# Two-layer conditioned attention with top-two mixture-of-experts blocks

A Trainium2 kernel in raw Bass, and a series of changes to it. Each change is traced through the code, then its result is given.

The kernel carries 8 batches of 128 tokens, features on the 128 partitions, through two layers, each an attention stage followed by a top-two choice among 8 experts. One block holds five engine programs: the sync engine loads and stores, the tensor engine multiplies into eight PSUM banks, Activation evacuates banks and computes `Exp`, `Ln` and `Gelu`, the vector engine reduces, splits and normalises, and the Pool engine splits expert weights and accumulates. In the first attention loop, scores for row group `r` use `bank[3 + r]`, the weighted values use `bank[7]` and the softmax sums use `bank[0]`, one batch after another. All order between engines is written by hand as semaphore increments and waits. Within the vector engine, `link` increments `dve_chain` and waits for it.

## The inputs

The reference program's inputs, by name, type and shape:

~~~text
x: float32 [8, 128, 128]
cond_512: float32 [8, 64]
L0_cond_W_dec: float32 [64, 3870]
L0_cond_b_dec: float32 [3870]
L0_cond_V: float32 [30, 128]
L0_ffn_q_w: float32 [128, 128]
L0_ffn_q_b: float32 [128]
L0_ffn_k_w: float32 [128, 64]
L0_ffn_k_b: float32 [64]
L0_ffn_v_w: float32 [128, 64]
L0_ffn_v_b: float32 [64]
L0_ffn_o_w: float32 [128, 128]
L0_ffn_o_b: float32 [128]
L0_ffn_router_w: float32 [128, 8]
L0_ffn_router_b: float32 [8]
L0_ffn_w1: float32 [8, 128, 256]
L0_ffn_b1: float32 [8, 256]
L0_ffn_w2: float32 [8, 256, 128]
L0_ffn_b2: float32 [8, 128]
L1_cond_k_aff_w: float32 [128, 64]
L1_cond_k_aff_b: float32 [128]
L1_cond_k_w: float32 [128, 128]
L1_cond_k_b: float32 [128]
L1_cond_o_aff_w: float32 [128, 64]
L1_cond_o_aff_b: float32 [128]
L1_cond_o_w: float32 [128, 128]
L1_cond_o_b: float32 [128]
L1_ffn_router_w: float32 [8, 128]
L1_ffn_w1: float32 [8, 128, 512]
L1_ffn_w2: float32 [8, 512, 128]
~~~

## The kernel

This version passes the check below. Parts that the changes do not touch are left out, as marked.

~~~python
from contextlib import ExitStack
import concourse.bass as bass
from concourse import mybir
BATCH, SEQ, D = 8, 128, 128
TOK = BATCH * SEQ
HALF = 512
HALVES = TOK // HALF
PER_HALF = HALF // SEQ
COND = 64
RANK = 30
HEADS, KPH = 16, 4
GROUPS = HEADS // 4
E = 8
CHUNKS = (256 // 128, 512 // 128)
H1, D1 = 16, D // 16
NEAR = H1 // 2 + 1
MOE_SCALE = 0.3
DEMOD_EPS = 1e-8
TOP_EPS = 1e-8
F32 = mybir.dt.float32
FR = mybir.dt.float32r
F16 = mybir.dt.float16
ALU = mybir.AluOpType
ACT = mybir.ActivationFunctionType
AX = mybir.AxisListType
def columns(*fields):
    at, found = 0, {}
    for name, width in fields:
        found[name] = (at, at + width)
        at += width
    return found, at
COND_AT, COND_W = columns(("wdec", RANK * D), ("ubias", 128), ("cond", BATCH), ("kaff", D), ("oaff", D))
QKV = 3 * HEADS * KPH
PROJ_AT, PROJ_W = columns(("vt", 128), ("w", QKV), ("bias", QKV), ("one", 1), ("mq", 1), ("mk", 1), ("vrep", 128))
CONST_AT, CONST_W = columns(
    ("ident", 128), ("wk", D), ("wk_t", D), ("wo_t", D), ("kb", D), ("ow", GROUPS * D), ("rw0", E), ("rw1", E),
    ("rb", BATCH * E), ("rank", BATCH * E), ("b1", E * CHUNKS[0]), ("ob0", 1), ("ob1", 1))
JOBS = [(layer, e, half) for layer in range(2) for e in range(E) for half in range(HALVES)]
CHUNK_LIST = [(j, fc) for j, (layer, _, _) in enumerate(JOBS) for fc in range(CHUNKS[layer])]
FIRST_CHUNK = {j: c for c, (j, fc) in enumerate(CHUNK_LIST) if fc == 0}
END_CHUNK = {j: c + 1 for c, (j, fc) in enumerate(CHUNK_LIST)}
JOBS_PER_LAYER = E * HALVES
WARM_UP = 14
LAG = 2
def program(nc, cond_pack, proj_pack, x_t, const_pack, sel_pack, w_layer0, w_layer1, out):
    with ExitStack() as ctx:
        def sb(name, shape, dt=F32):
            return ctx.enter_context(nc.sbuf_tensor(name, shape, dt))
        def sem(name):
            return ctx.enter_context(nc.semaphore(name))
        bank = [ctx.enter_context(nc.psum_tensor(f"bank{i}", [128, 512], F32)) for i in range(8)]
        early = sb("early", [128, COND_W])
        condp = early[0:COND + 1, :]
        ao = early[:, 0:GROUPS * TOK].rearrange("p (g n) -> p g n", g=GROUPS)
        projp = sb("projp", [128, PROJ_W])
        g = sb("g", [128, 3, 512])
# ... lines 57 to 61 left out
        def C(name):
            a, b = CONST_AT[name]
            return const[:, a:b]
        def PP(name):
            a, b = PROJ_AT[name]
            return projp[:, a:b]
        def CP(name):
            a, b = COND_AT[name]
            return condp[:, a:b]
# ... lines 71 to 102 left out
        parts = sb("parts", [128, BATCH, 2 * E], FR)
        comb_t = sb("comb_t", [16, HALVES, HALF], FR)
        style = sb("style", [128, 2, BATCH])
        style2 = sb("style2", [128, 2, BATCH])
        wsq = sb("wsq", [128, 2, D])
        demod = sb("demod", [128, 2, BATCH])
        wmod = sb("wmod", [128, BATCH, D])
        kx2 = val[:, 0:4, :].rearrange("p a b -> p (a b)").rearrange("p (b c) -> p b c", b=BATCH)
        gram = val[:, 4:6, :].rearrange("p t (s h) -> p t s h", s=H1)
        amat = val[:, 6:8, :].rearrange("p i (t s h) -> p i t s h", t=2, s=H1)
        dots = early[:, 0:2 * NEAR * D]
        att_t = early[:, 2 * NEAR * D:2 * NEAR * D + 2 * SEQ].rearrange("p (i c) -> p i c", i=2)
        diag = probs[:, 0, 0:2, :].rearrange("p a b -> p (a b)").rearrange("p (b c) -> p b c", b=BATCH)
        prod = probs[:, :, :, :].rearrange("p i a b -> p i (a b)")
        small = sb("small", [128, 2, 2, 2, H1])
        def view(t, first, dims):
            a = t[:, ...] if not isinstance(t, bass.AP) else t
            return bass.AP(tensor=a.tensor, offset=a.offset + first, ap=[list(a.ap[0]), *[list(x) for x in dims]])
        ld_proj, ld_cond, ld_x, ld_const = sem("ld_proj"), sem("ld_cond"), sem("ld_x"), sem("ld_const")
        ld_w = [sem("ld_w_even"), sem("ld_w_odd")]
        stored = sem("stored")
        zeros_made, consts_made = sem("zeros_made"), sem("consts_made")
        wstack_mm, wstack_done = sem("wstack_mm"), sem("wstack_done")
        u_mm, u_done = sem("u_mm"), sem("u_done")
        demod_mm, demod_read, diag_done = sem("demod_mm"), sem("demod_read"), sem("diag_done")
        wmod_mm, wmod_done, wsq_done, val_clear = sem("wmod_mm"), sem("wmod_done"), sem("wsq_done"), sem("val_clear")
        t_mm, t_hi, t_done = sem("t_mm"), sem("t_hi"), sem("t_done")
        proj_mm, k_hi, k_done, v_done, hs_done = sem("proj_mm"), sem("k_hi"), sem("k_done"), sem("v_done"), sem("hs_done")
        q_mm, q_hi, s1_mm, mx_done = sem("q_mm"), sem("q_hi"), sem("s1_mm"), sem("mx_done")
        negm_mm, q_done, s2_mm, exp_done = sem("negm_mm"), sem("q_done"), sem("s2_mm"), sem("exp_done")
        av_mm, log_done, inv_done, ao_done = sem("av_mm"), sem("log_done"), sem("inv_done"), sem("ao_done")
        mo_mm, mo_done, mo_split = sem("mo_mm"), sem("mo_done"), sem("mo_split")
        rt_mm, rt_sub, rt_exp, parts_done = sem("rt_mm"), sem("rt_sub"), sem("rt_exp"), sem("parts_done")
        parts_tr, comb_done, b2_mm, acc_init = sem("parts_tr"), sem("comb_done"), sem("b2_mm"), sem("acc_init")
        w_done, h_mm, gelu_done, hi_done, lo_done, y_mm = (
            sem("w_done"), sem("h_mm"), sem("gelu_done"), sem("hi_done"), sem("lo_done"), sem("y_mm"))
        cb_mm, cb_read, weighted_done, acc_done, x1_done = (
            sem("cb_mm"), sem("cb_read"), sem("weighted_done"), sem("acc_done"), sem("x1_done"))
        kx_dup = sem("kx_dup")
        kx_mm, kx_done, sub_done, soft_exp, a_done, prod_near, prod_far = (
            sem("kx_mm"), sem("kx_done"), sem("sub_done"), sem("soft_exp"), sem("a_done"), sem("prod_near"), sem("prod_far"))
        att_mm, att_read = sem("att_mm"), sem("att_read")
        out_done, mo_tile, mo_tile_read, acc_zero = sem("out_done"), sem("mo_tile"), sem("mo_tile_read"), sem("acc_zero")
        dve_chain, pool_chain = sem("dve_chain"), sem("pool_chain")
        block = ctx.enter_context(nc.Block())
        def weight_slot(k):
            return 512 * (k % 6) if k < E else 1024 * ((k - E + 1) % 3)
        def slot_free(k):
            if k < E:
                return k - 6 if k >= 6 else None
            return {0: 3, 1: 5, 2: 7}.get(k - E, k - 3)
        UNITS = [(kind, half, i) for half in range(HALVES)
                 for kind, n in (("k", GROUPS), ("v", half), ("hs", 1)) for i in range(n)]
        PROJ_BANKS = [3, 4, 5, 6, 7]
        def unit_free(u):
            kind = UNITS[u][0]
            n = sum(1 for x in UNITS[:u + 1] if x[0] == kind)
            return {"k": k_done, "v": v_done, "hs": hs_done}[kind], n
        @block.sync
        def _(sp):
            sp.dma_start(condp, cond_pack[:]).then_inc(ld_cond, 16)
            sp.dma_start(projp[:], proj_pack[:]).then_inc(ld_proj, 16)
            sp.dma_start(xT[:], x_t[:]).then_inc(ld_x, 16)
            sp.dma_start(const[:], const_pack[:]).then_inc(ld_const, 16)
            sp.dma_start(selp[:], sel_pack[:]).then_inc(ld_const, 16)
            for k in range(2 * E):
                if k >= 2:
                    sp.wait_ge(w_done, k - 1)
                layer, e = divmod(k, E)
                w = (w_layer0, w_layer1)[layer]
                width = 2 * CHUNKS[layer] * 128
                sp.dma_start(raw[:, k % 2, 0:width], w[:, e, :]).then_inc(ld_w[k % 2], 16)
            for half in range(HALVES):
                sp.wait_ge(out_done, half + 1)
                sp.dma_start(out[:, half * HALF:(half + 1) * HALF],
                             xhs[:, half * HALF:(half + 1) * HALF]).then_inc(stored, 16)
            sp.wait_ge(stored, 16 * HALVES)
        @block.tensor
        def _(pe):
            def mm(dst, lhs, rhs, start=True, stop=True, **kw):
                return nc.tensor.matmul(dst, lhs, rhs, start=start, stop=stop, **kw)
            pe.wait_ge(zeros_made, 1)
            for _ in range(WARM_UP):
                mm(bank[7][:], negm[:, 0, 0, :], negm[:, 0, :, :].rearrange("p g t -> p (g t)"))
            pe.wait_ge(ld_cond, 16)
            cond = CP("cond")
            a = COND_AT["wdec"][0]
            for k in range(RANK):
                mm(bank[0][:, 8 * k:8 * k + 8], condp[:, a + D * k:a + D * (k + 1)], cond)
            mm(bank[0][:, 240:248], CP("ubias"), cond)
            mm(bank[0][:, 248:256], CP("kaff"), cond)
            mm(bank[0][:, 256:264], CP("oaff"), cond).then_inc(u_mm, 1)
            pe.wait_ge(ld_proj, 16)
# ... lines 196 to 198 left out
            for b in range(BATCH):
                m = mm(bank[1 + b // PER_HALF][:, SEQ * (b % PER_HALF):SEQ * (b % PER_HALF + 1)],
                       urep[:, b, :, :].rearrange("p a b -> p (a b)"), xT[:, SEQ * b:SEQ * (b + 1)])
                if b % PER_HALF == PER_HALF - 1:
                    m.then_inc(t_mm, 1)
            pe.wait_ge(wstack_done, 1)
# ... lines 205 to 219 left out
            def queries(b):
                if b >= 2:
                    pe.wait_ge(q_done, b - 1)
                for G in range(GROUPS):
                    m = mm(bank[1 + b % 2][:, 128 * G:128 * (G + 1)], wst[:, 0, 128 * G:128 * (G + 1)],
                           ts[:, SEQ * b:SEQ * (b + 1)], start=G == 0, stop=False, skip_group_check=True)
                m.then_inc(q_mm, 1)
            def first_scores(b, r):
                if b >= 1:
                    pe.wait_ge(exp_done, 4 * (b - 1) + r + 1)
                rows = slice(32 * r, 32 * r + 8)
                for G in range(GROUPS):
                    m = mm(bank[3 + r][:, 128 * G:128 * (G + 1)], hi16[rows, b % 2, 128 * G:128 * (G + 1)],
                           kop[rows, G, SEQ * b:SEQ * (b + 1)], tile_position=(32 * r, 0))
                m.then_inc(s1_mm, 1)
            queries(0)
            for u in range(len(UNITS) - len(PROJ_BANKS), len(UNITS)):
                pe.wait_ge(*unit_free(u))
            pe.wait_ge(q_hi, 1)
            for r in range(4):
                first_scores(0, r)
            def minus_max(b):
                pe.wait_ge(mx_done, 4 * (b + 1))
                for G in range(GROUPS):
                    m = mm(bank[1 + b % 2][:, 128 * G:128 * (G + 1)], negm[:, b % 2, G, :], ident16[:],
                           start=False, stop=G == GROUPS - 1, skip_group_check=True)
                m.then_inc(negm_mm, 1)
            def sums(b, G):
                cols = slice(128 * G, 128 * (G + 1))
                for r in range(4):
                    h = 4 * G + r
                    mm(bank[7][32 * r:32 * r + 32, cols], val[:, b, 32 * h:32 * h + 32],
                       probs[:, b % 2, r, cols], tile_position=(0, 32 * r))
                for r in range(4):
                    m = mm(bank[0][32 * r:32 * r + 32, cols], ones32[:],
                           probs[:, b % 2, r, cols], tile_position=(0, 32 * r))
                if G == GROUPS - 1:
                    m.then_inc(av_mm, 1)
            def output_projection(half):
                pe.wait_ge(ao_done, PER_HALF * (half + 1))
                for G in range(GROUPS):
                    a = CONST_AT["ow"][0] + D * G
                    m = mm(bank[1 + half][:], const[:, a:a + D], ao[:, G, half * HALF:(half + 1) * HALF],
                           start=G == 0, stop=G == GROUPS - 1)
                m.then_inc(mo_mm, 1)
            minus_max(0)
            for b in range(BATCH):
                if b + 1 < BATCH:
                    queries(b + 1)
                pe.wait_ge(q_done, b + 1)
                for r in range(4):
                    rows = slice(32 * r, 32 * r + 32)
                    for G in range(GROUPS):
                        m = mm(bank[3 + r][:, 128 * G:128 * (G + 1)], kop[rows, G, SEQ * b:SEQ * (b + 1)],
                               qop[rows, b % 2, 128 * G:128 * (G + 1)], tile_position=(32 * r, 0))
                    m.then_inc(s2_mm, 1)
                if b + 1 < BATCH:
                    pe.wait_ge(q_hi, b + 2)
                if b + 1 < BATCH:
                    for r in range(4):
                        first_scores(b + 1, r)
                if b >= 1:
                    pe.wait_ge(ao_done, b)
                else:
                    pe.wait_ge(v_done, 1)
                pe.wait_ge(exp_done, 4 * (b + 1))
                sums(b, 0)
                sums(b, 1)
                sums(b, 2)
                if b + 1 < BATCH:
                    minus_max(b + 1)
                else:
                    output_projection(0)
                sums(b, 3)
            output_projection(1)
            pe.wait_ge(wsq_done, 2)
            for w in range(2):
                m = mm(bank[3][:, 8 * w:8 * w + 8], wsq[:, w, :], style2[:, w, :])
            m.then_inc(demod_mm, 1)
            def route(layer):
                for half in range(HALVES):
                    if layer == 0:
                        pe.wait_ge(mo_done, half + 1)
                    else:
                        pe.wait_ge(mo_tile_read, PER_HALF * (half + 1))
                    if layer == 0 and half == 0:
                        pe.wait_ge(ao_done, BATCH)
                    for t in range(half * PER_HALF, (half + 1) * PER_HALF):
                        m = mm(bank[0][:, E * t:E * (t + 1)], mo[:, SEQ * t:SEQ * (t + 1)], C(f"rw{layer}"))
                m.then_inc(rt_mm, 1)
                if layer == 0:
                    pe.wait_ge(diag_done, 1)
                    for b in range(BATCH):
                        m = mm(bank[5 + b // PER_HALF][:, SEQ * (b % PER_HALF):SEQ * (b % PER_HALF + 1)],
                               C("wk"), diag[:, b, :])
                    m.then_inc(wmod_mm, 1)
                pe.wait_ge(parts_done, layer + 1)
                for half in range(HALVES):
                    for t in range(PER_HALF):
                        m = nc.tensor.transpose(bank[(0, 7)[half]][0:16, 128 * t:128 * (t + 1)],
                                                parts[:, half * PER_HALF + t, :].bitcast(F32), C("ident"))
                    m.then_inc(parts_tr, 1)
                if layer == 0:
                    for half in range(HALVES):
                        pe.wait_ge(comb_done, half + 1)
                        mm(bank[(0, 7)[half]][:], selp[:, E * 128:], comb_t[:, half, :].bitcast(F32)).then_inc(b2_mm, 1)
            def slots(k, first, count):
                base = weight_slot(k) + 128 * first
                return slice(base, base + 128 * count)
            def first_product(c):
                j, fc = CHUNK_LIST[c]
                layer, e, half = JOBS[j]
                k = layer * E + e
                if fc == 0:
                    if j >= 2:
                        pe.wait_ge(cb_read, j - 1)
                    mm(bank[5 + j % 2][:], sel[:, 128 * e:128 * (e + 1)], comb_t[:, half, :]).then_inc(cb_mm, 1)
                    pe.wait_ge(w_done, k + 1)
                if c >= 3:
                    pe.wait_ge(gelu_done, c - 2)
                tokens = slice(half * HALF, (half + 1) * HALF)
                at = slots(k, fc, 1)
                dst = bank[1 + c % 3][:]
                if layer == 0 and c < 2:
                    pe.wait_ge(mo_done, HALVES)
                mm(dst, w_hi[:, at], mo_hi[:, tokens], stop=False)
                mm(dst, w_hi[:, at], mo_lo[:, tokens], start=False, stop=False)
                mm(dst, w_lo[:, at], mo_hi[:, tokens], start=False).then_inc(h_mm, 1)
# ... lines 348 to 355 left out
                at = slots(k, n + fc, 1)
                dst = bank[(4, 7)[j % 2]][:]
                mm(dst, w_hi[:, at], g_hi[:, c % 3, :], start=fc == 0, stop=False)
                mm(dst, w_hi[:, at], g_lo[:, c % 3, :], start=False, stop=False)
                mm(dst, w_lo[:, at], g_hi[:, c % 3, :], start=False, stop=fc == n - 1).then_inc(y_mm, 1)
            def experts(layer):
                first, end = FIRST_CHUNK[layer * JOBS_PER_LAYER], END_CHUNK[(layer + 1) * JOBS_PER_LAYER - 1]
                pe.wait_ge(mo_split, HALVES * (layer + 1))
                pe.wait_ge(comb_done, HALVES * (layer + 1))
                pe.wait_ge(wmod_done, 1)
                for c in range(first, end + LAG):
                    if c < end:
                        first_product(c)
                    if c - LAG >= first:
                        second_product(c - LAG)
            route(0)
            experts(0)
            for half in range(HALVES):
                pe.wait_ge(x1_done, half + 1)
                if half == 0:
                    pe.wait_ge(wmod_done, 1)
                for b in range(half * PER_HALF, (half + 1) * PER_HALF):
                    m = mm(bank[1 + half][:, SEQ * (b % PER_HALF):SEQ * (b % PER_HALF + 1)],
                           x1[:, SEQ * b:SEQ * (b + 1)], wmod[:, b, :])
                m.then_inc(kx_mm, 1)
            def output(b):
                pe.wait_ge(att_read, b + 1)
                if b >= 2:
                    pe.wait_ge(mo_tile_read, b - 1)
                mm(bank[5 + b % 2][:, 0:SEQ], C("wo_t"), att_t[:, b % 2, :]).then_inc(mo_tile, 1)
            for b in range(BATCH):
                if b >= 2:
                    pe.wait_ge(att_read, b - 1)
                pe.wait_ge(prod_near, b + 1)
                for s in range(H1):
                    if s == NEAR:
                        pe.wait_ge(prod_far, b + 1)
                    m = mm(bank[3 + b % 2][:, 0:128], prod[:, b % 2, 128 * s:128 * (s + 1)], C("ident"),
                           start=s == 0, stop=s == H1 - 1)
# ... lines 395 to 401 left out
        def _(act):
            def activate(dst, src, func, **kw):
                return nc.scalar.activation(dst, src, func, **kw)
            for b in range(BATCH):
                if b % PER_HALF == 0:
                    act.wait_ge(t_mm, b // PER_HALF + 1)
                activate(ts[:, SEQ * b:SEQ * (b + 1)],
                         bank[1 + b // PER_HALF][:, SEQ * (b % PER_HALF):SEQ * (b % PER_HALF + 1)],
                         ACT.Identity, bias=ubias[:, b:b + 1]).then_inc(t_hi, 1)
            nk = 0
            for u, (kind, half, i) in enumerate(UNITS):
# ... lines 413 to 416 left out
                if kind == "k":
                    if nk >= 2:
                        act.wait_ge(k_done, nk - 1)
                    activate(hi16[:, nk % 2, :], src, ACT.Copy).then_inc(k_hi, 1)
                    nk += 1
                else:
# ... lines 423 to 425 left out
            def query_parts(b):
                act.wait_ge(q_mm, b + 1)
                if b < 2:
                    act.wait_ge(k_done, GROUPS * HALVES)
                else:
                    act.wait_ge(q_done, b - 1)
                activate(hi16[:, b % 2, :], bank[1 + b % 2][:], ACT.Copy).then_inc(q_hi, 1)
            def inverse_sums(b):
                act.wait_ge(av_mm, b + 1)
                if b >= 1:
                    act.wait_ge(ao_done, b)
                activate(rz[:], bank[0][:], ACT.Ln).then_inc(log_done, 1)
                act.wait_ge(log_done, b + 1)
                activate(rz[:], rz[:], ACT.Exp, scale=-1.0).then_inc(inv_done, 1)
            nc.scalar.preload_act_table_set("natural_log_exp_and_others")
            query_parts(0)
            for b in range(BATCH):
# ... lines 443 to 446 left out
                for r in range(4):
                    act.wait_ge(s2_mm, 4 * b + r + 1)
                    if b >= 2 and r == 0:
                        act.wait_ge(av_mm, b - 1)
                    activate(probs[:, b % 2, r, :], bank[3 + r][:], ACT.Exp,
                             scale=float(KPH) ** -0.5).then_inc(exp_done, 1)
            inverse_sums(BATCH - 1)
            def soft(q):
                act.wait_ge(sub_done, q + 1)
                pair = amat[:, q % 2, :, :, :].rearrange("p t s h -> p (t s h)")
                activate(pair, pair, ACT.Exp, scale=float(D1) ** -0.5).then_inc(soft_exp, 1)
            def block_output(b):
                act.wait_ge(mo_tile, b + 1)
                activate(mo[:, SEQ * b:SEQ * (b + 1)], bank[5 + b % 2][:, 0:SEQ],
                         ACT.Identity, scale=demod[:, 1, b:b + 1], bias=C("ob1")).then_inc(mo_tile_read, 1)
            def routing(layer):
                act.wait_ge(rt_sub, layer + 1)
                activate(rt[:, 1, :, :], rt[:, 0, :, :], ACT.Exp).then_inc(rt_exp, 1)
            def experts(layer):
                for c in range(FIRST_CHUNK[layer * JOBS_PER_LAYER], END_CHUNK[(layer + 1) * JOBS_PER_LAYER - 1]):
                    j, fc = CHUNK_LIST[c]
                    _, e, half = JOBS[j]
                    act.wait_ge(h_mm, c + 1)
                    if c >= 3:
                        act.wait_ge(lo_done, c - 2)
                    if layer == 0:
                        a = CONST_AT["b1"][0] + CHUNKS[0] * e + fc
                        activate(g[:, c % 3, :], bank[1 + c % 3][:], ACT.Gelu, bias=const[:, a:a + 1]).then_inc(gelu_done, 1)
                    else:
                        activate(g[:, c % 3, :], bank[1 + c % 3][:], ACT.Gelu).then_inc(gelu_done, 1)
                    act.wait_ge(gelu_done, c + 1)
                    if c >= 3:
                        act.wait_ge(y_mm, c - 2)
                    activate(g_hi[:, c % 3, :], g[:, c % 3, :], ACT.Copy).then_inc(hi_done, 1)
                    if fc == 0:
                        act.wait_ge(cb_mm, j + 1)
                        if j >= 2:
                            act.wait_ge(weighted_done, j - 1)
                        activate(cbs[:, j % 2, :], bank[5 + j % 2][:], ACT.Copy).then_inc(cb_read, 1)
            for half in range(HALVES):
                act.wait_ge(mo_mm, half + 1)
                activate(mo[:, half * HALF:(half + 1) * HALF], bank[1 + half][:], ACT.Identity,
                         bias=C("ob0")).then_inc(mo_done, 1)
            act.wait_ge(demod_mm, 1)
            activate(demod[:].rearrange("p w b -> p (w b)"), bank[3][:, 0:2 * BATCH], ACT.Sqrt, bias=eps[:]).then_inc(demod_read, 1)
            routing(0)
            act.wait_ge(wmod_mm, 1)
            for b in range(BATCH):
                ins = activate(wmod[:, b, :], bank[5 + b // PER_HALF][:, SEQ * (b % PER_HALF):SEQ * (b % PER_HALF + 1)],
                               ACT.Copy, scale=style[:, 0, b:b + 1])
            ins.then_inc(wmod_done, 1)
            experts(0)
            for half in range(HALVES):
                act.wait_ge(kx_done, half + 1)
                rows = kx2[:, half * PER_HALF:(half + 1) * PER_HALF, :]
                activate(rows[:, :, 128:256], rows[:, :, 0:128], ACT.Copy).then_inc(kx_dup, 1)
                if half == 0:
                    soft(0)
            for b in range(BATCH):
# ... lines 506 to 508 left out
                if b >= 2:
                    act.wait_ge(mo_tile, b - 1)
                activate(att_t[:, b % 2, :], bank[3 + b % 2][:, 0:128], ACT.Copy,
                         scale=style[:, 1, b:b + 1]).then_inc(att_read, 1)
                if b >= 1:
                    block_output(b - 1)
            block_output(BATCH - 1)
            routing(1)
            experts(1)
        @block.vector
        def _(dve):
            v = nc.vector
            linked = [0]
            def link(ins):
                ins.then_inc(dve_chain, 1)
                linked[0] += 1
                dve.wait_ge(dve_chain, linked[0])
            v.memset(negm[:], 0.0).then_inc(zeros_made, 1)
            v.memset(urep[:], 0.0)
            v.memset(ones32[:], 1.0)
            link(v.memset(wst[:].bitcast(F32), 0.0))
            dve.wait_ge(u_mm, 1)
            for blk in range(4):
                v.tensor_copy(urep[:, :, blk, 0:RANK], view(bank[0], 0, [[1, BATCH], [8, RANK]]))
            v.tensor_copy(ubias[:], bank[0][:, 240:248])
            link(v.tensor_copy(style[:].rearrange("p w b -> p (w b)"), bank[0][:, 248:264]))
            v.tensor_tensor(style2[:], style[:], style[:], ALU.mult).then_inc(u_done, 1)
            dve.wait_ge(ld_proj, 16)
            dve.wait_ge(wstack_mm, 1)
            link(v.tensor_tensor(wfull[:], bank[3][:, 0:QKV], PP("bias"), ALU.add))
            v.tensor_copy(wc[:], wfull[:])
            link(v.tensor_copy(vst[:], PP("vrep")))
            for rows in (slice(32, 64), slice(96, 128)):
                v.tensor_tensor(vst[rows, :], PP("vrep")[rows, :], vst[rows, :].bitcast(F32), ALU.subtract)
                ins = v.tensor_tensor(wc[rows, :], wfull[rows, :], wc[rows, :].bitcast(F32), ALU.subtract)
            link(ins)
            for w in range(2):
                v.tensor_copy(view(wst[:, w, :], 0, [[32, HEADS], [4, 4], [1, KPH]]),
                              view(wc[:], 64 * w, [[KPH, HEADS], [0, 4], [1, KPH]]).bitcast(F32))
            v.tensor_copy(view(wst[:, 1, :], 16, [[32, HEADS]]), PP("one").to_broadcast([128, HEADS])).then_inc(wstack_done, 1)
            for b in range(BATCH):
                dve.wait_ge(t_hi, PER_HALF * (b // PER_HALF + 1))
                cols = slice(SEQ * b, SEQ * (b + 1))
                ins = v.scalar_tensor_tensor(
                    ts[64:128, cols], bank[1 + b // PER_HALF][64:128, SEQ * (b % PER_HALF):SEQ * (b % PER_HALF + 1)],
                    ubias[64:128, b:b + 1], ts[64:128, cols].bitcast(F32), ALU.add, ALU.subtract)
                if b % PER_HALF == PER_HALF - 1:
                    ins.then_inc(t_done, 1)
            nk = 0
            for u, (kind, half, i) in enumerate(UNITS):
# ... lines 559 to 570 left out
            v.tensor_copy(sel[:], selp[:, 0:E * 128])
            v.tensor_copy(ident16[:], C("ident")).then_inc(consts_made, 1)
            def normalise(b):
                dve.wait_ge(inv_done, b + 1)
                link(v.tensor_tensor(newton[:], bank[0][:], rz[:], ALU.mult))
                link(v.scalar_tensor_tensor(newton[:], newton[:], 2.0, rz[:], ALU.subtract, ALU.mult))
                v.scalar_tensor_tensor(ao[:, :, SEQ * b:SEQ * (b + 1)], bank[7][:].rearrange("p (g s) -> p g s", g=GROUPS),
                                       -1.0, newton[:].rearrange("p (g s) -> p g s", g=GROUPS),
                                       ALU.mult, ALU.mult).then_inc(ao_done, 1)
            for b in range(BATCH):
                for r in range(4):
                    dve.wait_ge(s1_mm, 4 * b + r + 1)
                    if b >= 2 and r == 0:
                        dve.wait_ge(negm_mm, b - 1)
                    v.tensor_reduce(negm[:, b % 2, :, 32 * r + 16:32 * r + 17],
                                    bank[3 + r][:].rearrange("p (g t) -> p g t", g=GROUPS),
                                    AX.X, ALU.max, negate=True).then_inc(mx_done, 1)
                dve.wait_ge(negm_mm, b + 1)
# ... lines 589 to 592 left out
                    normalise(b - 1)
            normalise(BATCH - 1)
            dve.wait_ge(demod_read, 1)
            link(v.reciprocal(demod[:], demod[:]))
            for b in range(BATCH):
                ins = v.tensor_scalar(diag[:, b, :], C("ident"), demod[:, 0, b:b + 1], None, ALU.mult)
            ins.then_inc(diag_done, 1)
            def split_output(layer):
                for half in range(HALVES):
                    tokens = slice(half * HALF, (half + 1) * HALF)
                    if layer == 0:
                        dve.wait_ge(mo_done, half + 1)
                    else:
                        dve.wait_ge(mo_tile_read, PER_HALF * (half + 1))
                    link(v.tensor_copy(mo_hi[:, tokens], mo[:, tokens]))
                    v.tensor_tensor(mo_lo[:, tokens], mo[:, tokens], mo_hi[:, tokens].bitcast(F32),
                                    ALU.subtract).then_inc(mo_split, 1)
            def routing(layer):
                wide = [128, BATCH, E]
                logits, p, one, key, two, rest = (rt[:, i, :, :] for i in (2, 1, 3, 4, 5, 6))
                top, inv, most, second, total = (rs[:, i, :, :] for i in (0, 1, 2, 3, 4))
                src = bank[0][:, 0:BATCH * E].rearrange("p (t e) -> p t e", t=BATCH)
                rank = C("rank").rearrange("p (t e) -> p t e", t=BATCH)
                def pick(dst, values, largest):
                    link(v.tensor_tensor(key, values, largest.to_broadcast(wide), ALU.is_equal))
                    link(v.tensor_tensor(key, key, rank, ALU.mult))
                    link(v.tensor_reduce(most, key, AX.X, ALU.max))
                    link(v.tensor_tensor(dst, key, most.to_broadcast(wide), ALU.is_equal))
                dve.wait_ge(rt_mm, layer + 1)
                if layer == 0:
                    link(v.tensor_tensor(logits, src, C("rb").rearrange("p (t e) -> p t e", t=BATCH), ALU.add))
                else:
                    link(v.tensor_copy(logits, src))
                link(v.tensor_reduce(top, logits, AX.X, ALU.max))
                v.tensor_tensor(rt[:, 0, :, :], logits, top.to_broadcast(wide), ALU.subtract).then_inc(rt_sub, 1)
                dve.wait_ge(rt_exp, layer + 1)
                link(v.tensor_reduce(total, p, AX.X, ALU.add))
                link(v.tensor_reduce(top, p, AX.X, ALU.max))
                pick(one, p, top)
                link(v.scalar_tensor_tensor(rest, one, -2.0, p, ALU.mult, ALU.add))
                link(v.tensor_reduce(second, rest, AX.X, ALU.max))
                pick(two, rest, second)
                link(v.tensor_tensor(one, one, two, ALU.add))
                v.tensor_tensor(one, one, p, ALU.mult)
                link(v.tensor_tensor(inv, top, second, ALU.add))
                if layer == 0:
                    link(v.scalar_tensor_tensor(inv, total, TOP_EPS, inv, ALU.mult, ALU.add))
                link(v.reciprocal(inv, inv))
                link(v.tensor_tensor(one, one, inv.to_broadcast(wide), ALU.mult))
                link(v.tensor_copy(parts[:, :, 0:E], one))
                v.tensor_tensor(parts[:, :, E:2 * E], one, parts[:, :, 0:E].bitcast(F32),
                                ALU.subtract).then_inc(parts_done, 1)
                for half in range(HALVES):
                    dve.wait_ge(parts_tr, layer * HALVES + half + 1)
                    v.tensor_copy(comb_t[:, half, :], bank[(0, 7)[half]][0:16, :]).then_inc(comb_done, 1)
                if layer == 0:
                    for half in range(HALVES):
                        dve.wait_ge(b2_mm, half + 1)
                        v.tensor_copy(acc[:, half * HALF:(half + 1) * HALF], bank[(0, 7)[half]][:]).then_inc(acc_init, 1)
            def weigh(j):
                dve.wait_ge(y_mm, END_CHUNK[j])
                dve.wait_ge(cb_read, j + 1)
                if j >= 2:
                    dve.wait_ge(acc_done, j - 1)
                v.tensor_tensor(weighted[:, j % 2, :], bank[(4, 7)[j % 2]][:], cbs[:, j % 2, :],
                                ALU.mult).then_inc(weighted_done, 1)
            def experts(layer):
                first, end = FIRST_CHUNK[layer * JOBS_PER_LAYER], END_CHUNK[(layer + 1) * JOBS_PER_LAYER - 1]
                for c in range(first, end + LAG):
                    if c < end:
                        dve.wait_ge(hi_done, c + 1)
                        if c >= 3:
                            dve.wait_ge(y_mm, c - 2)
                        v.tensor_tensor(g_lo[:, c % 3, :], g[:, c % 3, :], g_hi[:, c % 3, :].bitcast(F32),
                                        ALU.subtract).then_inc(lo_done, 1)
                    d = c - LAG
                    if first <= d and END_CHUNK[CHUNK_LIST[d][0]] == d + 1:
                        weigh(CHUNK_LIST[d][0])
# ... lines 671 to 678 left out
            def keys(half):
                dve.wait_ge(kx_mm, half + 1)
                v.tensor_tensor(kx2[:, half * PER_HALF:(half + 1) * PER_HALF, 0:128],
                                bank[1 + half][:].rearrange("p (t c) -> p t c", t=PER_HALF),
                                view(C("kb"), 0, [[0, PER_HALF], [1, 128]]), ALU.add).then_inc(kx_done, 1)
            def scores(q):
                i = q % 2
# ... lines 686 to 727 left out
            for half in range(HALVES):
                tokens = slice(half * HALF, (half + 1) * HALF)
                dve.wait_ge(acc_done, 2 * JOBS_PER_LAYER)
                v.tensor_tensor(xhs[:, tokens], acc[:, tokens], x1[:, tokens], ALU.add).then_inc(out_done, 1)
        @block.gpsimd
        def _(pool):
            p = nc.gpsimd
            p.memset(val[:], 0.0).then_inc(val_clear, 1)
            def split_weights(k):
                if k >= 2 * E:
                    return
                width = 2 * CHUNKS[k // E] * 128
                pool.wait_ge(ld_w[k % 2], 16 * (k // 2 + 1))
                if slot_free(k) is not None:
                    pool.wait_ge(y_mm, END_CHUNK[slot_free(k) * HALVES + HALVES - 1])
                at = slice(weight_slot(k), weight_slot(k) + width)
                p.tensor_copy(w_hi[:, at], raw[:, k % 2, 0:width]).then_inc(pool_chain, 1)
                pool.wait_ge(pool_chain, k + 1)
                p.tensor_tensor(w_lo[:, at], raw[:, k % 2, 0:width], w_hi[:, at].bitcast(F32),
                                ALU.subtract).then_inc(w_done, 1)
            def accumulate(j):
                half = JOBS[j][2]
                tokens = slice(half * HALF, (half + 1) * HALF)
                pool.wait_ge(weighted_done, j + 1)
                if j >= 1:
                    pool.wait_ge(acc_done, j)
                p.tensor_tensor(acc[:, tokens], acc[:, tokens], weighted[:, j % 2, :], ALU.add).then_inc(acc_done, 1)
            def layer_of_experts(layer):
                for e in range(E):
                    k = layer * E + e
                    if layer == 0 and e in (1, 2, 4, 6):
                        split_weights({1: 6, 2: 7, 4: 8, 6: 9}[e])
                    elif layer == 1:
                        split_weights(k + 2)
                    for half in range(HALVES):
                        accumulate(k * HALVES + half)
            for k in range(6):
                split_weights(k)
                if k == 0:
                    pool.wait_ge(ld_const, 32)
                    for w, name in enumerate(("wk_t", "wo_t")):
                        p.tensor_tensor(wsq[:, w, :], C(name), C(name), ALU.mult).then_inc(wsq_done, 1)
            pool.wait_ge(acc_init, HALVES)
            layer_of_experts(0)
            pool.wait_ge(x1_done, HALVES)
            p.memset(acc[:], 0.0).then_inc(acc_zero, 1)
            for b in range(BATCH):
                i = b % 2
                pool.wait_ge(a_done, b // 2 + 1)
                if b >= 2:
                    pool.wait_ge(att_mm, b - 1)
                p.tensor_tensor(prod[:, i, NEAR * 128:].rearrange("p (s h d) -> p s h d", s=H1 - NEAR, h=H1),
                                view(amat[:, b // 2 % 2, b % 2, :, :], H1 * NEAR, [[H1, H1 - NEAR], [1, H1], [0, D1]]),
                                view(kx2[:, b, :], D1 * (H1 - 1), [[-D1, H1 - NEAR], [D1, H1], [1, D1]]),
                                ALU.mult).then_inc(prod_far, 1)
            pool.wait_ge(acc_zero, 1)
            layer_of_experts(1)
def kernel(**inputs):
# ... lines 786 to 800 left out
    V = t["L0_cond_V"]
# ... lines 802 to 804 left out
    def first_columns(q):
        return q.reshape(-1, HEADS, 2 * KPH)[:, :, :KPH].reshape(-1, HEADS * KPH)
# ... lines 807 to 820 left out
    rank = np.tile(np.arange(E, 0, -1).astype(f32), (128, BATCH))
    const_pack = np.concatenate([
        np.eye(128, dtype=f32), t["L1_cond_k_w"], t["L1_cond_k_w"].T, t["L1_cond_o_w"].T,
        np.tile(t["L1_cond_k_b"], (128, 1)), ow.reshape(128, GROUPS * D),
        t["L0_ffn_router_w"], t["L1_ffn_router_w"].T, np.tile(t["L0_ffn_router_b"], (128, BATCH)), rank,
# ... lines 826 to 829 left out
    sel_pack = np.concatenate([sel.reshape(16, E * 128), np.tile(t["L0_ffn_b2"], (2, 1))], 1)
    def expert_weights(w1, w2, chunks):
        return np.concatenate([w1.transpose(1, 0, 2), w2.reshape(E, chunks, 128, D).transpose(2, 0, 1, 3)
                               .reshape(128, E, chunks * D)], 2)
# ... lines 834 to 841 left out
    for name, a in arrays.items():
        a = np.ascontiguousarray(a)
        feed[f"in_{name}"] = a
        args.append(nc.dram_tensor(f"in_{name}", a.shape, mybir.dt.from_np(a.dtype), kind="ExternalInput").ap())
    args.append(nc.dram_tensor("out_t", (D, TOK), F32, kind="ExternalOutput").ap())
# ... lines 847 to 850 left out
~~~

## The check

Each version is built for the chip and then run in the instruction-level simulator with its race detector on. The run must end, and the outputs must be finite and agree with the reference within bounds. A version can fail by a data race (a PSUM bank conflict among them), a semaphore race, a deadlock, NaN or inf, wrong values, a read of memory that it has not written, or a refusal by the build. The simulator fills memory that was never written with NaN and refuses most reads of bytes that still belong to an earlier tile.

## Change 1, to the kernel above

~~~diff
--- before.py
+++ after.py
@@ -524,7 +524,6 @@
                 linked[0] += 1
                 dve.wait_ge(dve_chain, linked[0])
             v.memset(negm[:], 0.0).then_inc(zeros_made, 1)
-            v.memset(urep[:], 0.0)
             v.memset(ones32[:], 1.0)
             link(v.memset(wst[:].bitcast(F32), 0.0))
             dve.wait_ge(u_mm, 1)
~~~

The change removes the memset that zeroes `urep` before the four `tensor_copy` calls fill columns `0:RANK` of its blocks. Two things are to be checked: whether every element of `urep` that the matmuls into `bank[1 + b // PER_HALF]` read has been written, and whether the `dve_chain` link on the memset of `wst` orders the remaining memsets before their readers.

The output `bank[1 + b // PER_HALF]` is written on all 128 partitions, so the operand `urep[:, b, :, :].rearrange("p a b -> p (a b)")` has 128 columns. At least four blocks of at least 30 columns allow one split of 128: 4 blocks of 32. The vector engine's copies fill `urep[:, :, blk, 0:RANK]` with `RANK = 30`. For each of the 8 values of `b`, columns 30 and 31 of every block, 8 of the 128, get nothing from them. The deleted `v.memset(urep[:], 0.0)` was the write that filled those 8.

The link on `v.memset(wst[:].bitcast(F32), 0.0)` raises `dve_chain` to 1 and holds the vector engine before its copies; the memsets of `negm` and `ones32` stand ahead of it on the same queue. None of the three touches `urep`, so the link supplies nothing for the missing columns.

The matmul for `b = 0` reads all 128 columns, 8 of them never written. On a chip, leftover SBUF bytes would pass through the bank into `ts`.

Verdict: it reads memory that it has not written, or goes out of bounds.

Result: the version read memory that it had not written, or went out of bounds.

~~~text
RuntimeError: Attempt to read data for sbuf tensor urep (id: 18) accessed memory that's partially uninitialized
~~~

## Change 2, to the kernel above

~~~diff
--- before.py
+++ after.py
@@ -181,9 +181,6 @@
         def _(pe):
             def mm(dst, lhs, rhs, start=True, stop=True, **kw):
                 return nc.tensor.matmul(dst, lhs, rhs, start=start, stop=stop, **kw)
-            pe.wait_ge(zeros_made, 1)
-            for _ in range(WARM_UP):
-                mm(bank[7][:], negm[:, 0, 0, :], negm[:, 0, :, :].rearrange("p g t -> p (g t)"))
             pe.wait_ge(ld_cond, 16)
             cond = CP("cond")
             a = COND_AT["wdec"][0]
@@ -523,8 +520,8 @@
                 ins.then_inc(dve_chain, 1)
                 linked[0] += 1
                 dve.wait_ge(dve_chain, linked[0])
-            v.memset(negm[:], 0.0).then_inc(zeros_made, 1)
             v.memset(urep[:], 0.0)
+            v.memset(negm[:], 0.0)
             v.memset(ones32[:], 1.0)
             link(v.memset(wst[:].bitcast(F32), 0.0))
             dve.wait_ge(u_mm, 1)
~~~

The change removes the warm-up matmuls into `bank[7]` with their wait on `zeros_made`, and moves the memset of `negm` behind that of `urep` without an increment. Two things are to be checked: whether the zeros in `negm` are ordered before `minus_max` reads them, and whether every element of `bank[7]` that is read later is written by a matmul that remains.

`v.memset(negm[:], 0.0)` is now the second of four memsets, ahead of `link(v.memset(wst[:].bitcast(F32), 0.0))`. The Trainium skill's page "PSUM — Partial Sum Buffer" states that the VectorE queue is strict FIFO. Much later on that queue, four `tensor_reduce` instructions per batch each fill column `32 * r + 16` of every group and raise `mx_done`. `minus_max(b)` waits for `mx_done` at `4 * (b + 1)`, so it reads 4 reduced columns and 124 zeros per group, all written. The wait on `zeros_made` left together with its increment, so nothing is parked on it.

Of the reads of `bank[7]` in the printed lines (those of the `PROJ_BANKS` units are left out), `normalise` takes 128 by 512 elements; `sums` writes 4 row groups of 32 by 4 column groups of 128, the whole bank. `routing` reads rows `0:16`, filled by four transposes of 128 columns. The copy to `acc` and `weigh` read 512 columns that full-width matmuls write. Those matmul groups open with `start` true, so none adds to the warm-up's zeros.

Verdict: it passes the check.

Result: the version passed the check.

## Change 3, on top of change 2

~~~diff
--- before.py
+++ after.py
@@ -121,7 +121,7 @@
         ld_proj, ld_cond, ld_x, ld_const = sem("ld_proj"), sem("ld_cond"), sem("ld_x"), sem("ld_const")
         ld_w = [sem("ld_w_even"), sem("ld_w_odd")]
         stored = sem("stored")
-        zeros_made, consts_made = sem("zeros_made"), sem("consts_made")
+        consts_made = sem("consts_made")
         wstack_mm, wstack_done = sem("wstack_mm"), sem("wstack_done")
         u_mm, u_done = sem("u_mm"), sem("u_done")
         demod_mm, demod_read, diag_done = sem("demod_mm"), sem("demod_read"), sem("diag_done")
@@ -241,16 +241,16 @@
                     m = mm(bank[1 + b % 2][:, 128 * G:128 * (G + 1)], negm[:, b % 2, G, :], ident16[:],
                            start=False, stop=G == GROUPS - 1, skip_group_check=True)
                 m.then_inc(negm_mm, 1)
-            def sums(b, G):
-                cols = slice(128 * G, 128 * (G + 1))
-                for r in range(4):
+            def sums(b, r):
+                pe.wait_ge(exp_done, 4 * b + r + 1)
+                for G in range(GROUPS):
+                    cols = slice(128 * G, 128 * (G + 1))
                     h = 4 * G + r
                     mm(bank[7][32 * r:32 * r + 32, cols], val[:, b, 32 * h:32 * h + 32],
                        probs[:, b % 2, r, cols], tile_position=(0, 32 * r))
-                for r in range(4):
                     m = mm(bank[0][32 * r:32 * r + 32, cols], ones32[:],
                            probs[:, b % 2, r, cols], tile_position=(0, 32 * r))
-                if G == GROUPS - 1:
+                if r == 3:
                     m.then_inc(av_mm, 1)
             def output_projection(half):
                 pe.wait_ge(ao_done, PER_HALF * (half + 1))
@@ -272,21 +272,21 @@
                     m.then_inc(s2_mm, 1)
                 if b + 1 < BATCH:
                     pe.wait_ge(q_hi, b + 2)
-                if b + 1 < BATCH:
-                    for r in range(4):
-                        first_scores(b + 1, r)
                 if b >= 1:
                     pe.wait_ge(ao_done, b)
                 else:
                     pe.wait_ge(v_done, 1)
-                pe.wait_ge(exp_done, 4 * (b + 1))
-                sums(b, 0)
+                for r in range(4):
+                    if b + 1 < BATCH:
+                        first_scores(b + 1, r)
+                    if r == 1:
+                        sums(b, 0)
                 sums(b, 1)
-                sums(b, 2)
                 if b + 1 < BATCH:
                     minus_max(b + 1)
                 else:
                     output_projection(0)
+                sums(b, 2)
                 sums(b, 3)
             output_projection(1)
             pe.wait_ge(wsq_done, 2)
~~~

The change makes `sums` work by row group `r` with its own `exp_done` wait, interleaves it with `first_scores`, moves `minus_max` and `output_projection(0)` forward, and drops `zeros_made`. Two things are to be checked: whether each `sums(b, r)` reads only rows of `probs` that its `exp_done` count covers, and whether the new order leaves no cycle among the waits on `exp_done`, `mx_done` and `ao_done`.

Activation fills `probs[:, b % 2, r, :]` in four instructions per batch, each raising `exp_done`, so row `r` of batch `b` is complete at `4 * b + r + 1`. `sums(b, r)` waits for exactly that count, and of `probs` its eight matmuls read only `probs[:, b % 2, r, cols]` with the same `r`. `av_mm` rises once per batch, on the last matmul of `sums(b, 3)`. The Trainium skill's page "TensorE: Matmul & The Clock Gate" has matmuls complete in program order, so that count covers all four calls, and `act.wait_ge(av_mm, b - 1)` guards the slot's reuse.

In trip `b`, the matmuls raising `s2_mm` to `4 * b + 4` precede the `ao_done` wait, so the exponentials can run. `ao_done` at `b` comes from `normalise(b - 1)`, which needs `inv_done` and so `av_mm` at `b`, raised at the end of trip `b - 1`. `minus_max(b + 1)` needs reductions of `first_scores(b + 1, r)`, all four issued before it; none needs `sums(b, 2)` or `sums(b, 3)`. In the last trip `output_projection(0)` needs `ao_done` at 4, with 7 already passed. Each of these waits points backwards.

Verdict: it passes the check.

Result: the version passed the check.

## Change 4, on top of change 3

~~~diff
--- before.py
+++ after.py
@@ -40,7 +40,6 @@
 FIRST_CHUNK = {j: c for c, (j, fc) in enumerate(CHUNK_LIST) if fc == 0}
 END_CHUNK = {j: c + 1 for c, (j, fc) in enumerate(CHUNK_LIST)}
 JOBS_PER_LAYER = E * HALVES
-WARM_UP = 14
 LAG = 2
 def program(nc, cond_pack, proj_pack, x_t, const_pack, sel_pack, w_layer0, w_layer1, out):
     with ExitStack() as ctx:
@@ -142,7 +141,7 @@
         kx_mm, kx_done, sub_done, soft_exp, a_done, prod_near, prod_far = (
             sem("kx_mm"), sem("kx_done"), sem("sub_done"), sem("soft_exp"), sem("a_done"), sem("prod_near"), sem("prod_far"))
         att_mm, att_read = sem("att_mm"), sem("att_read")
-        out_done, mo_tile, mo_tile_read, acc_zero = sem("out_done"), sem("mo_tile"), sem("mo_tile_read"), sem("acc_zero")
+        out_done, mo_tile, acc_zero = sem("out_done"), sem("mo_tile"), sem("acc_zero")
         dve_chain, pool_chain = sem("dve_chain"), sem("pool_chain")
         block = ctx.enter_context(nc.Block())
         def weight_slot(k):
@@ -295,10 +294,7 @@
             m.then_inc(demod_mm, 1)
             def route(layer):
                 for half in range(HALVES):
-                    if layer == 0:
-                        pe.wait_ge(mo_done, half + 1)
-                    else:
-                        pe.wait_ge(mo_tile_read, PER_HALF * (half + 1))
+                    pe.wait_ge(mo_done, layer * HALVES + half + 1)
                     if layer == 0 and half == 0:
                         pe.wait_ge(ao_done, BATCH)
                     for t in range(half * PER_HALF, (half + 1) * PER_HALF):
@@ -359,7 +355,6 @@
                 first, end = FIRST_CHUNK[layer * JOBS_PER_LAYER], END_CHUNK[(layer + 1) * JOBS_PER_LAYER - 1]
                 pe.wait_ge(mo_split, HALVES * (layer + 1))
                 pe.wait_ge(comb_done, HALVES * (layer + 1))
-                pe.wait_ge(wmod_done, 1)
                 for c in range(first, end + LAG):
                     if c < end:
                         first_product(c)
@@ -377,9 +372,8 @@
                 m.then_inc(kx_mm, 1)
             def output(b):
                 pe.wait_ge(att_read, b + 1)
-                if b >= 2:
-                    pe.wait_ge(mo_tile_read, b - 1)
-                mm(bank[5 + b % 2][:, 0:SEQ], C("wo_t"), att_t[:, b % 2, :]).then_inc(mo_tile, 1)
+                mm(bank[5 + b // PER_HALF][:, SEQ * (b % PER_HALF):SEQ * (b % PER_HALF + 1)],
+                   C("wo_t"), att_t[:, b % 2, :]).then_inc(mo_tile, 1)
             for b in range(BATCH):
                 if b >= 2:
                     pe.wait_ge(att_read, b - 1)
@@ -454,8 +448,11 @@
                 activate(pair, pair, ACT.Exp, scale=float(D1) ** -0.5).then_inc(soft_exp, 1)
             def block_output(b):
                 act.wait_ge(mo_tile, b + 1)
-                activate(mo[:, SEQ * b:SEQ * (b + 1)], bank[5 + b % 2][:, 0:SEQ],
-                         ACT.Identity, scale=demod[:, 1, b:b + 1], bias=C("ob1")).then_inc(mo_tile_read, 1)
+                ins = activate(mo[:, SEQ * b:SEQ * (b + 1)],
+                               bank[5 + b // PER_HALF][:, SEQ * (b % PER_HALF):SEQ * (b % PER_HALF + 1)],
+                               ACT.Identity, scale=demod[:, 1, b:b + 1], bias=C("ob1"))
+                if b % PER_HALF == PER_HALF - 1:
+                    ins.then_inc(mo_done, 1)
             def routing(layer):
                 act.wait_ge(rt_sub, layer + 1)
                 activate(rt[:, 1, :, :], rt[:, 0, :, :], ACT.Exp).then_inc(rt_exp, 1)
@@ -596,11 +593,9 @@
             ins.then_inc(diag_done, 1)
             def split_output(layer):
                 for half in range(HALVES):
+                    n = layer * HALVES + half
                     tokens = slice(half * HALF, (half + 1) * HALF)
-                    if layer == 0:
-                        dve.wait_ge(mo_done, half + 1)
-                    else:
-                        dve.wait_ge(mo_tile_read, PER_HALF * (half + 1))
+                    dve.wait_ge(mo_done, n + 1)
                     link(v.tensor_copy(mo_hi[:, tokens], mo[:, tokens]))
                     v.tensor_tensor(mo_lo[:, tokens], mo[:, tokens], mo_hi[:, tokens].bitcast(F32),
                                     ALU.subtract).then_inc(mo_split, 1)
~~~

The change replaces `mo_tile_read` by `mo_done`, packs four `output` tiles into each of `bank[5]` and `bank[6]`, and drops the `wmod_done` wait in the tensor engine's `experts`. Two things are to be checked: whether the reads filling `wmod` end before `first_product` writes `bank[5 + j % 2]`, and whether `output(b + 1)` is kept apart from `block_output(b)` reading the same bank.

In `route(0)` the tensor engine writes `bank[5]` and `bank[6]` and raises `wmod_mm`. Activation then reads them in eight instructions into `wmod[:, b, :]`, four per bank, and only the last raises `wmod_done`. After the rest of `route(0)` the tensor engine enters `experts(0)`, whose remaining waits ahead of its loop are `mo_split` at 2 and `comb_done` at 2. `mo_split` leads back to `mo_done`. `comb_done` leads through `parts_done` to `rt_exp`, which Activation raises before it comes to the eight reads. `first_product(0)` has `j = 0`, so it skips the `cb_read` wait, and its `w_done` wait follows the first matmul. That matmul writes `bank[5 + j % 2][:]`, all of `bank[5]`, while Activation may still be reading batches 0 to 3 there: a race.

At the second place, `output(b + 1)` waits only for `att_read` at `b + 2`, which Activation raises before `block_output(b)`. With four batches sharing a bank, that count does not cover the read of `bank[5]`. This second fault belongs to the second layer's attention, which the tensor engine reaches only after `experts(0)`.

Verdict: it fails with a data race.

Result: the version failed with a data race.

~~~text
PsumBankConflict: PSUM bank conflict (core 0): PE WRITE(bank5) and the earlier Activation READ(bank5) both use PSUM bank 5, partitions 0-31, and nothing orders them: the earlier instruction is Activation instruction #81 and engine PE is only synchronized with Activation instructions through #77. Two engines may not access one 2048-byte PSUM bank within the same 32-partition quadrant at the same time, reads included and whether or not their bytes overlap (here partitions 0-127 on Activation and 0-127 on PE): the bank is one single-ported RAM per partition and the hardware does not arbitrate. On trn2 the NEFF runs to completion and NRT reports TRAINIUM_NC_ERROR_TYPE_PSUM_COLLISION (NRT_EXEC_COMPLETED_WITH_ERR, code 1004), a colliding read can return corrupted data and a colliding Activation or DVE write is mostly dropped; measured for every pairing of a PE write, an Activation read or write and a DVE read or write in one block, clean across quadrants and across banks. Order the two with a semaphore wait, or put them on different banks. (neuron-cc's scheduler fences such pairs, in a pass concourse does not run; Tile serializes the accesses to each PSUM bank.)
[cut]
~~~

## Change 5, on top of change 3

~~~diff
--- before.py
+++ after.py
@@ -40,7 +40,6 @@
 FIRST_CHUNK = {j: c for c, (j, fc) in enumerate(CHUNK_LIST) if fc == 0}
 END_CHUNK = {j: c + 1 for c, (j, fc) in enumerate(CHUNK_LIST)}
 JOBS_PER_LAYER = E * HALVES
-WARM_UP = 14
 LAG = 2
 def program(nc, cond_pack, proj_pack, x_t, const_pack, sel_pack, w_layer0, w_layer1, out):
     with ExitStack() as ctx:
@@ -248,9 +247,10 @@
                     h = 4 * G + r
                     mm(bank[7][32 * r:32 * r + 32, cols], val[:, b, 32 * h:32 * h + 32],
                        probs[:, b % 2, r, cols], tile_position=(0, 32 * r))
+                for r in range(4):
                     m = mm(bank[0][32 * r:32 * r + 32, cols], ones32[:],
                            probs[:, b % 2, r, cols], tile_position=(0, 32 * r))
-                if r == 3:
+                if G == GROUPS - 1:
                     m.then_inc(av_mm, 1)
             def output_projection(half):
                 pe.wait_ge(ao_done, PER_HALF * (half + 1))
~~~

The change puts the `ones32` matmuls of `sums` in an inner loop over `r` and ties the `av_mm` increment to `G` instead of `r`. Two things are to be checked: whether `h` and the slices of `bank[7]` and `probs` use the caller's `r` for every `G`, and whether `av_mm` rises by the one per `b` that `inverse_sums` counts on.

The new `for r in range(4):` has the indent of `for G in range(GROUPS):`, so it runs after the `G` loop has ended. During the `G` loop `r` is still the caller's, so `h`, the rows of `bank[7]` and the slices of `probs` agree for every `G`. The first place holds.

After that loop `G` stays at 3 and `cols` at `384:512`. The condition `G == GROUPS - 1` is therefore true in each call, and `av_mm` rises by 4 per `b` where `inverse_sums` counts on 1. The `ones32` matmuls also leave columns `0:384` of `bank[0]` unwritten by `sums`.

A third place is met before either. Each call now reads all four rows of `probs`, whatever row it waited for. `sums(0, 0)` waits for `exp_done` at 1, and `first_scores(1, 1)` just before it waited for 2. Rows 0 and 1 are covered; the matmul with inner `r = 2` reads `probs[:, 0, 2, cols]`, which Activation completes only at count 3. This read races with that write, and it precedes the first `av_mm` increment, which rides on `r = 3`.

Verdict: it fails with a data race.

Result: the version failed with a data race.

~~~text
RaceCondition: Single-core race (core 0)
READ(probs) without proper synchronization with prior op WRITE(probs) which is Activation instruction #22, but this READ is only synchronized with Activation instructions through #21.
Prior Instruction I-2040 : ACT Activation wait:S[s2_mm]>=3 out=[dt.float32@probs_set+1024:[[4096, 128], [1, 512]]] in=[dt.float32@bank5_set:[[512, 128], [1, 512]], 0, 0.5, 0] func=ActivationFunctionType.Exp  update:S[exp_done]++1
Current Instruction I-238 :  PE Matmult out=[dt.float32@bank0_set+33152:[[512, 32], [1, 128]]] in=[dt.float32@probs_set+1408:[[4096, 128], [1, 128]], dt.float32@ones32_set:[[32, 128], [1, 32]]] start_tensor_calc=True stop_tensor_calc=True tile_size=(128, 32) tile_position=(0, 64) 
~~~

## Change 6, on top of change 3

~~~diff
--- before.py
+++ after.py
@@ -40,7 +40,6 @@
 FIRST_CHUNK = {j: c for c, (j, fc) in enumerate(CHUNK_LIST) if fc == 0}
 END_CHUNK = {j: c + 1 for c, (j, fc) in enumerate(CHUNK_LIST)}
 JOBS_PER_LAYER = E * HALVES
-WARM_UP = 14
 LAG = 2
 def program(nc, cond_pack, proj_pack, x_t, const_pack, sel_pack, w_layer0, w_layer1, out):
     with ExitStack() as ctx:
@@ -272,6 +271,9 @@
                     m.then_inc(s2_mm, 1)
                 if b + 1 < BATCH:
                     pe.wait_ge(q_hi, b + 2)
+                if b + 1 < BATCH:
+                    for r in range(4):
+                        first_scores(b + 1, r)
                 if b >= 1:
                     pe.wait_ge(ao_done, b)
                 else:
~~~

The change deletes `WARM_UP` and adds a loop calling `first_scores(b + 1, r)` for all four rows before the `ao_done` wait, keeping the later interleaved calls. Two things are to be checked: whether the vector engine's waits for `s1_mm` at `4 * b + r + 1` match the increments made, and whether every write of `bank[3 + r]` is ordered against the `tensor_reduce` that reads it.

Each `first_scores` call raises `s1_mm` once. Four calls before the loop bring it to 4; in trip `b = 0` the added loop brings it to 8, and the interleaved calls bring it to 12. The vector engine's reductions for batch 1 wait for 5, 6, 7 and 8, so the added calls alone release them. Over the whole loop there are 4 + 7 × 8 = 60 increments against a highest wait of 32, and batch 2's waits for 9 to 12 are met by batch 1's second set.

In `bank[3]`, the added `first_scores(1, 0)` writes scores and raises `s1_mm` to 5, and the `tensor_reduce` for batch 1, `r = 0`, starts reading. The tensor engine then passes `pe.wait_ge(v_done, 1)`, already met when it waited on the last five units. The second `first_scores(1, 0)` waits for `exp_done` at 1, which the first call had already seen. Neither wait concerns that reduction, so its matmul writes `bank[3]` while the vector engine may be reading it: a race. The wrong counts for batch 2 come later.

Verdict: it fails with a data race.

Result: the version failed with a data race.

~~~text
PsumBankConflict: PSUM bank conflict (core 0): PE WRITE(bank3) and the earlier DVE READ(bank3) both use PSUM bank 3, partitions 0-31, and nothing orders them: the earlier instruction is DVE instruction #48 and engine PE is only synchronized with DVE instructions through #47. Two engines may not access one 2048-byte PSUM bank within the same 32-partition quadrant at the same time, reads included and whether or not their bytes overlap (here partitions 0-127 on DVE and 0-127 on PE): the bank is one single-ported RAM per partition and the hardware does not arbitrate. On trn2 the NEFF runs to completion and NRT reports TRAINIUM_NC_ERROR_TYPE_PSUM_COLLISION (NRT_EXEC_COMPLETED_WITH_ERR, code 1004), a colliding read can return corrupted data and a colliding Activation or DVE write is mostly dropped; measured for every pairing of a PE write, an Activation read or write and a DVE read or write in one block, clean across quadrants and across banks. Order the two with a semaphore wait, or put them on different banks. (neuron-cc's scheduler fences such pairs, in a pass concourse does not run; Tile serializes the accesses to each PSUM bank.)
[cut]
~~~

## Change 7, on top of change 3

~~~diff
--- before.py
+++ after.py
@@ -40,7 +40,6 @@
 FIRST_CHUNK = {j: c for c, (j, fc) in enumerate(CHUNK_LIST) if fc == 0}
 END_CHUNK = {j: c + 1 for c, (j, fc) in enumerate(CHUNK_LIST)}
 JOBS_PER_LAYER = E * HALVES
-WARM_UP = 14
 LAG = 2
 def program(nc, cond_pack, proj_pack, x_t, const_pack, sel_pack, w_layer0, w_layer1, out):
     with ExitStack() as ctx:
@@ -286,7 +285,6 @@
                     minus_max(b + 1)
                 else:
                     output_projection(0)
-                sums(b, 2)
                 sums(b, 3)
             output_projection(1)
             pe.wait_ge(wsq_done, 2)
~~~

The change deletes `WARM_UP` and removes the call `sums(b, 2)` that stood between `minus_max` or `output_projection(0)` and `sums(b, 3)`. Two things are to be checked: whether all rows of `bank[0]` and `bank[7]` that `inverse_sums` and `normalise` read are written for each `b`, and whether the `av_mm` increment in `sums(b, 3)` covers every read of `probs` for that `b`.

`sums(b, r)` writes rows `32 * r:32 * r + 32` of `bank[7]` and `bank[0]`, 512 columns in four groups. The calls left are `r = 0`, 1 and 3, so rows `64:96` get nothing from `sums` for any `b`. The earlier matmuls on the conditioning vectors wrote `bank[0]` only in columns `0:264`: 30 times 8, then three more of 8. In rows `64:96`, columns `264:512` have no value.

`av_mm` still rises once per `b`, since `sums(b, 3)` meets `r == 3`. By the Trainium skill's page "TensorE: Matmul & The Clock Gate", matmuls complete in program order, so the increment covers the reads of rows 0, 1 and 3 of `probs`; row 2 has no reader. The second place holds, and the count releases Activation.

`inverse_sums(0)` then passes `act.wait_ge(av_mm, b + 1)` and reads `bank[0][:]` whole for `ACT.Ln`, 32 partitions by 248 columns of it never written. `normalise(0)` would take rows `64:96` of `bank[7]` without batch 0's values too, but it waits for `inv_done`, behind this read. On a chip the heads of row group 2 would be garbage.

Verdict: it reads memory that it has not written, or goes out of bounds.

Result: the version read memory that it had not written, or went out of bounds.

~~~text
RuntimeError: Attempt to read data for psum tensor bank0 (id: 1) accessed memory that's partially uninitialized
~~~
